# Moving the second layer's K and V context projections ahead of the first attention groups, and onto the scalar engine

A Trainium2 kernel in raw Bass, reviewed for correctness before it was run.

## The reference

~~~python
import numpy as np
import jax
import jax.numpy as jnp
def _softmax(x, axis=-1):
    return jax.nn.softmax(x, axis=axis)
def _gelu(x):
    return jax.nn.gelu(x, approximate=True)
def _silu(x):
    return jax.nn.silu(x)
def _sigmoid(x):
    return jax.nn.sigmoid(x)
def _layernorm(x, axis=-1, eps=1e-05):
    m = jnp.mean(x, axis=axis, keepdims=True)
    v = jnp.var(x, axis=axis, keepdims=True)
    return (x - m) / jnp.sqrt(v + eps)
def _scatter_add(tgt, idx, src, axis=0):
    return tgt.at[idx].add(src)
def _segment_sum(src, seg, n):
    return jax.ops.segment_sum(src, seg, n)
kernel_name = 'mk_xattn_seq_d2_seqx_r4_09ae41'
def setup_inputs(seed: int=0):
    np.random.seed(seed)
    _w = jnp.asarray
    def _rec_inputs():
        import jax
        import jax.numpy as jnp
        _rk = jax.random.key(seed)
        x = 7.22e-05 + 1 * jax.random.normal(jax.random.fold_in(_rk, 1), (2, 1024, 256), jnp.float32)
        _lenS = 1024 - jax.random.randint(jax.random.fold_in(_rk, 7), (2,), 0, max(1, 1024 // 4) + 1, jnp.int32)
        _lenS2 = 77 - jax.random.randint(jax.random.fold_in(_rk, 8), (2,), 0, max(1, 77 // 4) + 1, jnp.int32)
        _ctx_1024P = jax.random.normal(jax.random.fold_in(_rk, 11), (2, 16, 256), jnp.float32)
        _ctx_1024c = jax.random.dirichlet(jax.random.fold_in(_rk, 511), 0.3 * jnp.ones((16,), jnp.float32), (2, 77))
        _ctx_1024t = jnp.einsum('bsk,bkd->bsd', _ctx_1024c, _ctx_1024P)
        _ctx_1024t = _ctx_1024t * jax.lax.rsqrt(jnp.mean(jnp.square(_ctx_1024t)) + 1e-12) * 0.953939
        ctx_1024 = 0.00208318 + 0.999174 * (_ctx_1024t + 0.3 * jax.random.normal(jax.random.fold_in(_rk, 611), (2, 77, 256), jnp.float32))
        return (x, ctx_1024)
    x, ctx_1024 = _rec_inputs()
    def _L0_xattn_setup():
        import jax, jax.numpy as jnp
        import numpy as np
        from functools import partial
        HEADS = 16
        DIM_HEAD = 64
        SCALE = DIM_HEAD ** (-0.5)
        MAX_ALLOWABLE = 256 * 256 * 8
        EPS = 1e-05
        def ln32(x, scale, bias):
            x32 = x.astype(jnp.float32)
            mean = jnp.mean(x32, axis=-1, keepdims=True)
            var = jnp.mean(jnp.square(x32 - mean), axis=-1, keepdims=True)
            y = (x32 - mean) * jax.lax.rsqrt(var + EPS) * scale.astype(jnp.float32) + bias.astype(jnp.float32)
            return y.astype(x.dtype)
        def heads_to_batch(t):
            b, s, d = t.shape
            return t.reshape(b, s, HEADS, d // HEADS).transpose(0, 2, 1, 3).reshape(b * HEADS, s, d // HEADS)
        def batch_to_heads(t):
            bh, s, dh = t.shape
            return t.reshape(bh // HEADS, HEADS, s, dh).transpose(0, 2, 1, 3).reshape(bh // HEADS, s, dh * HEADS)
        def _max_pow2(n):
            i = 1
            while n % 2 == 0:
                i *= 2
                n //= 2
            return i
        def sdpa(q, k, v):
            scores = jnp.einsum('bid,bjd->bij', q, k) * SCALE
            probs = jax.nn.softmax(scores, axis=2)
            return jnp.einsum('bij,bjd->bid', probs, v)
        def lowmem_attention(q, k, v):
            dimprod = q.shape[0] * q.shape[1] * k.shape[1]
            true_divisor = dimprod / MAX_ALLOWABLE
            if true_divisor < 1:
                n_splits = 1
            elif true_divisor >= q.shape[0]:
                n_splits = q.shape[0]
            else:
                nearest_pow2 = 2 ** np.round(np.log2(true_divisor))
                n_splits = int(min(_max_pow2(q.shape[0]), nearest_pow2))
            nq, nk, nv = [h.reshape(n_splits, h.shape[0] // n_splits, h.shape[-2], h.shape[-1]) for h in (q, k, v)]
            outs = jax.lax.scan(lambda c, a: (None, sdpa(*a)), None, (nq, nk, nv))[1]
            return outs.reshape(-1, outs.shape[-2], outs.shape[-1])
        def attention(x, ctx, Wq, Wkv, Wo, bo):
            q = x @ Wq
            k, v = jnp.split(ctx @ Wkv, 2, axis=-1)
            out = lowmem_attention(heads_to_batch(q), heads_to_batch(k), heads_to_batch(v))
            return batch_to_heads(out) @ Wo + bo
        def geglu_ff(x, Wff1, bff1, Wff2, bff2):
            h = x @ Wff1 + bff1
            lin, gelu = jnp.split(h, 2, axis=-1)
            h = lin * (gelu * jax.nn.sigmoid(1.702 * gelu))
            return h @ Wff2 + bff2
        key = jax.random.key(seed)
        ks = jax.random.split(key, 12)
        B, S, D, CTX = (4, 512, 256, 77)
        s = 0.02
        return {'hidden_states': jax.random.normal(ks[0], (B, S, D), jnp.float32), 'context': jax.random.normal(ks[1], (B, CTX, D), jnp.float32), 'Wq1': jax.random.normal(ks[2], (D, D), jnp.float32) * s, 'Wkv1': jax.random.normal(ks[3], (D, 2 * D), jnp.float32) * s, 'Wo1': jax.random.normal(ks[4], (D, D), jnp.float32) * s, 'bo1': jnp.zeros((D,), jnp.float32), 'Wq2': jax.random.normal(ks[5], (D, D), jnp.float32) * s, 'Wkv2': jax.random.normal(ks[6], (D, 2 * D), jnp.float32) * s, 'Wo2': jax.random.normal(ks[7], (D, D), jnp.float32) * s, 'bo2': jnp.zeros((D,), jnp.float32), 'Wff1': jax.random.normal(ks[8], (D, 8 * D), jnp.float32) * s, 'bff1': jnp.zeros((8 * D,), jnp.float32), 'Wff2': jax.random.normal(ks[9], (4 * D, D), jnp.float32) * s, 'bff2': jnp.zeros((D,), jnp.float32), 'ln1_s': jnp.ones((D,), jnp.float32), 'ln1_b': jnp.zeros((D,), jnp.float32), 'ln2_s': jnp.ones((D,), jnp.float32), 'ln2_b': jnp.zeros((D,), jnp.float32), 'ln3_s': jnp.ones((D,), jnp.float32), 'ln3_b': jnp.zeros((D,), jnp.float32)}
    _L0_xattn_all = _L0_xattn_setup()
    _L0_xattn_in = {k: v for k, v in _L0_xattn_all.items() if k in ('Wq1', 'Wkv1', 'Wo1', 'bo1', 'Wq2', 'Wkv2', 'Wo2', 'bo2', 'Wff1', 'bff1', 'Wff2', 'bff2', 'ln1_s', 'ln1_b', 'ln2_s', 'ln2_b', 'ln3_s', 'ln3_b')}
    del _L0_xattn_all
    def _L1_xattn_setup():
        import jax, jax.numpy as jnp
        import numpy as np
        H = 256
        EPS = 1e-08
        def rms_norm(x, w):
            rms = jax.lax.rsqrt(jnp.mean(x * x, axis=-1, keepdims=True) + EPS)
            return w * (x * rms)
        key = jax.random.key(seed)
        ks = jax.random.split(key, 12)
        B, S = (8, 512)
        scale = 1.0 / np.sqrt(H)
        return {'q': jax.random.normal(ks[0], (B, S, H), jnp.float32), 'k': jax.random.normal(ks[1], (B, S, H), jnp.float32), 'v': jax.random.normal(ks[2], (B, S, H), jnp.float32), 'Wq': jax.random.normal(ks[3], (H, H), jnp.float32) * scale, 'bq': jnp.zeros((H,), jnp.float32), 'Wk': jax.random.normal(ks[4], (H, H), jnp.float32) * scale, 'bk': jnp.zeros((H,), jnp.float32), 'Wv': jax.random.normal(ks[5], (H, H), jnp.float32) * scale, 'bv': jnp.zeros((H,), jnp.float32), 'Wfc': jax.random.normal(ks[6], (H, H), jnp.float32) * scale, 'bfc': jnp.zeros((H,), jnp.float32), 'norm_w': jnp.ones((H,), jnp.float32)}
    _L1_xattn_all = _L1_xattn_setup()
    _L1_xattn_in = {k: v for k, v in _L1_xattn_all.items() if k in ('Wq', 'bq', 'Wk', 'bk', 'Wv', 'bv', 'Wfc', 'bfc', 'norm_w')}
    del _L1_xattn_all
    return {'x': x, 'ctx_1024': ctx_1024, 'L0_xattn_Wq1': _L0_xattn_in['Wq1'], 'L0_xattn_Wkv1': _L0_xattn_in['Wkv1'], 'L0_xattn_Wo1': _L0_xattn_in['Wo1'], 'L0_xattn_bo1': _L0_xattn_in['bo1'], 'L0_xattn_Wq2': _L0_xattn_in['Wq2'], 'L0_xattn_Wkv2': _L0_xattn_in['Wkv2'], 'L0_xattn_Wo2': _L0_xattn_in['Wo2'], 'L0_xattn_bo2': _L0_xattn_in['bo2'], 'L0_xattn_Wff1': _L0_xattn_in['Wff1'], 'L0_xattn_bff1': _L0_xattn_in['bff1'], 'L0_xattn_Wff2': _L0_xattn_in['Wff2'], 'L0_xattn_bff2': _L0_xattn_in['bff2'], 'L0_xattn_ln1_s': _L0_xattn_in['ln1_s'], 'L0_xattn_ln1_b': _L0_xattn_in['ln1_b'], 'L0_xattn_ln2_s': _L0_xattn_in['ln2_s'], 'L0_xattn_ln2_b': _L0_xattn_in['ln2_b'], 'L0_xattn_ln3_s': _L0_xattn_in['ln3_s'], 'L0_xattn_ln3_b': _L0_xattn_in['ln3_b'], 'L1_xattn_Wq': _L1_xattn_in['Wq'], 'L1_xattn_bq': _L1_xattn_in['bq'], 'L1_xattn_Wk': _L1_xattn_in['Wk'], 'L1_xattn_bk': _L1_xattn_in['bk'], 'L1_xattn_Wv': _L1_xattn_in['Wv'], 'L1_xattn_bv': _L1_xattn_in['bv'], 'L1_xattn_Wfc': _L1_xattn_in['Wfc'], 'L1_xattn_bfc': _L1_xattn_in['bfc'], 'L1_xattn_norm_w': _L1_xattn_in['norm_w']}
def reference(x, ctx_1024, L0_xattn_Wq1, L0_xattn_Wkv1, L0_xattn_Wo1, L0_xattn_bo1, L0_xattn_Wq2, L0_xattn_Wkv2, L0_xattn_Wo2, L0_xattn_bo2, L0_xattn_Wff1, L0_xattn_bff1, L0_xattn_Wff2, L0_xattn_bff2, L0_xattn_ln1_s, L0_xattn_ln1_b, L0_xattn_ln2_s, L0_xattn_ln2_b, L0_xattn_ln3_s, L0_xattn_ln3_b, L1_xattn_Wq, L1_xattn_bq, L1_xattn_Wk, L1_xattn_bk, L1_xattn_Wv, L1_xattn_bv, L1_xattn_Wfc, L1_xattn_bfc, L1_xattn_norm_w):
    import jax
    import jax.numpy as jnp
    def _L0_xattn_ref(hidden_states, context, Wq1, Wkv1, Wo1, bo1, Wq2, Wkv2, Wo2, bo2, Wff1, bff1, Wff2, bff2, ln1_s, ln1_b, ln2_s, ln2_b, ln3_s, ln3_b):
        import jax, jax.numpy as jnp
        import numpy as np
        from functools import partial
        HEADS = 16
        DIM_HEAD = 64
        SCALE = DIM_HEAD ** (-0.5)
        MAX_ALLOWABLE = 256 * 256 * 8
        EPS = 1e-05
        def ln32(x, scale, bias):
            x32 = x.astype(jnp.float32)
            mean = jnp.mean(x32, axis=-1, keepdims=True)
            var = jnp.mean(jnp.square(x32 - mean), axis=-1, keepdims=True)
            y = (x32 - mean) * jax.lax.rsqrt(var + EPS) * scale.astype(jnp.float32) + bias.astype(jnp.float32)
            return y.astype(x.dtype)
        def heads_to_batch(t):
            b, s, d = t.shape
            return t.reshape(b, s, HEADS, d // HEADS).transpose(0, 2, 1, 3).reshape(b * HEADS, s, d // HEADS)
        def batch_to_heads(t):
            bh, s, dh = t.shape
            return t.reshape(bh // HEADS, HEADS, s, dh).transpose(0, 2, 1, 3).reshape(bh // HEADS, s, dh * HEADS)
        def _max_pow2(n):
            i = 1
            while n % 2 == 0:
                i *= 2
                n //= 2
            return i
        def sdpa(q, k, v):
            scores = jnp.einsum('bid,bjd->bij', q, k) * SCALE
            probs = jax.nn.softmax(scores, axis=2)
            return jnp.einsum('bij,bjd->bid', probs, v)
        def lowmem_attention(q, k, v):
            dimprod = q.shape[0] * q.shape[1] * k.shape[1]
            true_divisor = dimprod / MAX_ALLOWABLE
            if true_divisor < 1:
                n_splits = 1
            elif true_divisor >= q.shape[0]:
                n_splits = q.shape[0]
            else:
                nearest_pow2 = 2 ** np.round(np.log2(true_divisor))
                n_splits = int(min(_max_pow2(q.shape[0]), nearest_pow2))
            nq, nk, nv = [h.reshape(n_splits, h.shape[0] // n_splits, h.shape[-2], h.shape[-1]) for h in (q, k, v)]
            outs = jax.lax.scan(lambda c, a: (None, sdpa(*a)), None, (nq, nk, nv))[1]
            return outs.reshape(-1, outs.shape[-2], outs.shape[-1])
        def attention(x, ctx, Wq, Wkv, Wo, bo):
            q = x @ Wq
            k, v = jnp.split(ctx @ Wkv, 2, axis=-1)
            out = lowmem_attention(heads_to_batch(q), heads_to_batch(k), heads_to_batch(v))
            return batch_to_heads(out) @ Wo + bo
        def geglu_ff(x, Wff1, bff1, Wff2, bff2):
            h = x @ Wff1 + bff1
            lin, gelu = jnp.split(h, 2, axis=-1)
            h = lin * (gelu * jax.nn.sigmoid(1.702 * gelu))
            return h @ Wff2 + bff2
        x = hidden_states
        x = attention(ln32(x, ln1_s, ln1_b), ln32(x, ln1_s, ln1_b), Wq1, Wkv1, Wo1, bo1) + x
        x = attention(ln32(x, ln2_s, ln2_b), context, Wq2, Wkv2, Wo2, bo2) + x
        x = geglu_ff(ln32(x, ln3_s, ln3_b), Wff1, bff1, Wff2, bff2) + x
        return x
    def _L1_xattn_ref(q, k, v, Wq, bq, Wk, bk, Wv, bv, Wfc, bfc, norm_w):
        import jax, jax.numpy as jnp
        import numpy as np
        H = 256
        EPS = 1e-08
        def rms_norm(x, w):
            rms = jax.lax.rsqrt(jnp.mean(x * x, axis=-1, keepdims=True) + EPS)
            return w * (x * rms)
        Q = jnp.einsum('bsh,oh->bso', q, Wq) + bq
        K = jnp.einsum('bsh,oh->bso', k, Wk) + bk
        V = jnp.einsum('bsh,oh->bso', v, Wv) + bv
        scores = jnp.einsum('bqh,bkh->bqk', Q, K) / jnp.sqrt(jnp.float32(H))
        attn = jax.nn.softmax(scores, axis=-1)
        attn_out = jnp.einsum('bqk,bkh->bqh', attn, V)
        out = jnp.einsum('bsh,oh->bso', attn_out, Wfc) + bfc
        return rms_norm(out + q, norm_w)
    x = _L0_xattn_ref(x, ctx_1024, L0_xattn_Wq1, L0_xattn_Wkv1, L0_xattn_Wo1, L0_xattn_bo1, L0_xattn_Wq2, L0_xattn_Wkv2, L0_xattn_Wo2, L0_xattn_bo2, L0_xattn_Wff1, L0_xattn_bff1, L0_xattn_Wff2, L0_xattn_bff2, L0_xattn_ln1_s, L0_xattn_ln1_b, L0_xattn_ln2_s, L0_xattn_ln2_b, L0_xattn_ln3_s, L0_xattn_ln3_b)
    x = _L1_xattn_ref(x, ctx_1024, ctx_1024, L1_xattn_Wq, L1_xattn_bq, L1_xattn_Wk, L1_xattn_bk, L1_xattn_Wv, L1_xattn_bv, L1_xattn_Wfc, L1_xattn_bfc, L1_xattn_norm_w)
    return x
_drawn_inputs = setup_inputs
def setup_inputs(seed=0):
    import zlib
    import numpy as np
    out = dict(_drawn_inputs(seed))
    spreads = {'L0_xattn_bo1': (0.0, 0.425),
     'L0_xattn_bo2': (0.0, 0.398),
     'L0_xattn_bff1': (0.0, 0.525),
     'L0_xattn_bff2': (0.0, 0.334),
     'L0_xattn_ln1_s': (1.0, 0.6),
     'L0_xattn_ln1_b': (0.0, 0.8),
     'L0_xattn_ln2_s': (1.0, 0.6),
     'L0_xattn_ln2_b': (0.0, 2.0),
     'L0_xattn_ln3_s': (1.0, 0.6),
     'L0_xattn_ln3_b': (0.0, 2.0),
     'L1_xattn_bq': (0.0, 1.452),
     'L1_xattn_bk': (0.0, 2.0),
     'L1_xattn_bv': (0.0, 0.411),
     'L1_xattn_bfc': (0.0, 0.41),
     'L1_xattn_norm_w': (1.0, 0.2)}
    factors = {'L0_xattn_Wq1': 8.0,
     'L0_xattn_Wkv1': 5.247,
     'L0_xattn_Wo1': 5.506,
     'L0_xattn_Wq2': 64.0,
     'L0_xattn_Wkv2': 5.093,
     'L0_xattn_Wo2': 5.126}
    for name, (base, spread) in spreads.items():
        noise = np.random.default_rng([zlib.crc32(name.encode()), seed]).standard_normal(out[name].shape)
        drawn = base * np.exp(spread * noise) if base else spread * noise
        out[name] = jnp.asarray(drawn.astype(out[name].dtype))
    for name, factor in factors.items():
        out[name] = (out[name] * factor).astype(out[name].dtype)
    return out
~~~

## The kernel before

This version passed the check below.

Parts that the change does not touch are left out, as marked.

~~~python
from contextlib import ExitStack
import numpy as np
import concourse.bass as bass
from concourse import mybir
F32 = mybir.dt.float32
F32R = mybir.dt.float32r
F16 = mybir.dt.float16
BF16 = mybir.dt.bfloat16
I32 = mybir.dt.int32
ACT = mybir.ActivationFunctionType
ALU = mybir.AluOpType
AX = mybir.AxisListType
P = 128
B, S, D = 2, 1024, 256
T = B * S
NC = D // P
TILES = T // P
BLK = 512
BLOCKS = T // BLK
TPB = BLK // P
H, DH = 16, 16
HG = 4
GROUPS = B * H // HG
GPB = GROUPS // B
KC = S // P
CTX = 77
CTXP = 96
CTXE = CTX + 1
F = 4 * D
FC = F // P
TILE_ROWS, HT = 64, 2
HP = HG // HT
PARTS = 2
RING = 8
RING_2 = 6
HID_RING = 4
FF_LAG = 3
ROWS = 3 * DH
MROW = ROWS
KROWS = ROWS + PARTS
M_UNIT = 2.0 ** -15
BOUND_BITS = 202
SLOTS = 4
SCALE = 64 ** -0.5
L1_SCALE = 1.0 / 16.0
LN_EPS = 1e-5
RMS_EPS = 1e-8
Q_RUNS = ((0, 2), (2, 1))
K_RUNS = ((0, 1), (1, 2))
RUNS = HT * len(Q_RUNS)
HEADS = (0, 2, 1, 3)
COL_LN = 0
COL_FF = 12
COL_BQ, COL_BK, COL_BV = 28, 30, 32
N_COLS = 34
ROW_BO1, ROW_BO2, ROW_BFF2, ROW_W, ROW_BFC = range(5)
def build(nc, a):
    with ExitStack() as ctx:
        ends, sizes = {}, {}
        def sb(name, shape, dt=F32):
            t = ctx.enter_context(nc.sbuf_tensor(name, shape, dt))
# ... lines 62 to 66 left out
        def sem(name):
            return ctx.enter_context(nc.semaphore(name))
        def scratch(name, shape, dt):
            return nc.dram_tensor(name, shape, dt).ap()
# ... lines 71 to 130 left out
        unfit = sb("unfit", [P, 2])
        kT, vT, g1, cb = (sb(n, [P, NC, B * CTX]) for n in ("kT", "vT", "g1", "cb"))
        vw = sb("vw", [P, B, D])
        s1 = probs[:, :, :, :].rearrange("p a b c -> p (a b c)")[:, 0:BLOCKS * TPB * CTX].rearrange(
# ... lines 135 to 138 left out
        ps = ctx.enter_context(nc.psum_tensor("ps", [P, 8, BLK], F32))
        ST, PV, MISC = 4, 6, 7
        ST_RING = (4, 5, 7)
        CHAIN = 2
        x_in = [sem(f"x_in{i}") for i in range(BLOCKS)]
        w_in = {n: sem(f"{n}_in") for n in ("cols", "rows", "wqkv1", "wo1", "w2", "wo2", "wff", "wl1", "ctx", "k2")}
        k_in = [sem(f"k_in{i}") for i in range(SLOTS)]
        q_in = [[sem(f"q_in{h}{i}") for i in range(SLOTS)] for h in range(2)]
# ... lines 147 to 161 left out
        v_full, v_done = sem("v_full"), sem("v_done")
        su_full, su_done = sem("su_full"), sem("su_done")
        w1_hi, w1_lo, w2_split, x_hi_done, x_lo_done, hid_hi_done, hid_lo_done = (
            sem(n) for n in ("w1_hi", "w1_lo", "w2_split", "x_hi_done", "x_lo_done", "hid_hi_done", "hid_lo_done"))
# ... lines 166 to 176 left out
        IDENTS_SET, V_PADS_SET, MASK_SET, EARLY_SET, CONSTS = 5, 7, 8, 10, 17
        block = ctx.enter_context(nc.Block())
        LN1, ATT1, LN2, ATT2, LN3, X3 = range(6)
        LAST = GROUPS - 1
# ... lines 181 to 183 left out
        def rows_of(tile, n):
            return slice(TILE_ROWS * tile, TILE_ROWS * tile + n)
        def max_rows(tile):
            return slice(TILE_ROWS * tile + MROW, TILE_ROWS * tile + KROWS)
        TURNS = [(LN1, blk) for blk in range(BLOCKS)]
        TURNS += [(phase, 2 * b + i) for att, ln in ((ATT1, LN2), (ATT2, LN3)) for b in range(B)
                  for phase in (att, ln) for i in range(2)]
        TURNS += [(X3, blk) for blk in range(BLOCKS)]
        def turn_bank(phase, blk, c):
            if phase == LN1:
                return 2 * (blk % 2) + c
            return c if (phase, blk) == (ATT1, BLOCKS - 1) else CHAIN + c
        def out_bank(k):
            return CHAIN + k % 2 if k < 2 * TILES else WIDE[k % TPB]
        def proj_bank(u):
            return (4 if u < PROJ_2 else CHAIN) + u % 2
        def part(u):
            return part_1[:, u % RING, :, 0:width(u)] if u < PROJ_2 else part_2[:, (u - PROJ_2) % RING_2, :, :]
        def stored(u):
            return part_out[u % RING] if u < PROJ_2 else part2_out[(u - PROJ_2) % RING_2]
        CHAIN_1, CHAIN_2 = 17, 12
        TAIL = (1, 1, 1, 1, 1, 2, 1, 2, 1, 2, 2, 2)
        AHEAD, FIRST_S2 = 6, (0, 1, 0, 1, 0, 1, 0, 1) + (0,) * 8
        UNITS = 8
        def pieces(G, n):
            if G < len(PIECES_1):
                return PIECES_1[G][n]
            return PIECES_2[G - GROUPS // 2][n] if G >= GROUPS // 2 else 0
        PIECES_1 = ((1, 0, 1, 0, 1, 0, 1, 0), (1, 0, 1, 0, 1, 0, 0, 0))
        PIECES_2 = ((0, 0, 0, 0, 0, 0, 0, 1), (1, 0, 1, 0, 1, 0, 1, 0), (1, 0, 1, 0, 1, 0, 1, 0), (1, 0, 1, 0, 1, 0, 0, 0))
        SETUP_UNITS = ((2, 1), (2, 3), (2, 5), (3, 0), (3, 2), (3, 4), (3, 6), (4, 1), (4, 3))
        FF_PIECES = (1, 2, 2, 2, 2, 1, 1, 1)
        assert sum(TAIL) == CHAIN_1 == AHEAD + sum(FIRST_S2) + sum(pieces(G, n) for G in range(4) for n in range(UNITS))
        assert sum(FF_PIECES) == CHAIN_2 == sum(pieces(G, n) for G in range(4, GROUPS) for n in range(UNITS))
        LINEAR, GATE, WIDE = 4, 5, (0, 1, 6, 7)
        def x3_step(n):
            blk, i = divmod(n - FF_LAG - FC, FC)
            return (blk, i) if 0 <= blk < BLOCKS - 1 and n < FC * BLOCKS + FF_LAG else (0, None)
        def chunk_used(eng, n):
            blk, f = divmod(n, FC)
            if f == FC - 1:
                eng.wait_ge(y_full, 2 * TILES + TPB * (blk + 1))
            else:
                eng.wait_ge(narrowed, (FC - 1) * blk + f + 1)
        LEAD = 4
        ON_DVE = 3
        def maxima_split(eng, e):
            eng.wait_ge(m_step, 3 * min(e + 1, ON_DVE))
            if e >= ON_DVE:
                eng.wait_ge(m_parts, 3 * (e + 1 - ON_DVE))
        def st_tile(G, k, h):
            return 64 * G + 4 * k + h
        def st_bank(n):
            return ST_RING[n % len(ST_RING)]
        TURN_1, TURN_0 = 5, 13
        def s_tile(G, j, i):
            return 32 * G + 2 * j + i
        def s_slot(G, j, i):
            shifted = G > 0 and TURN_1 - LEAD <= j < TURN_0 - LEAD
            return (i + shifted) % 2
        def turn_slot(G, k):
            return 1 if k == TURN_0 and G < LAST else 0
        EARLY = 2
        PROJ = [(k, o, blk) for blk in range(2) for k in "qk" for o in range(NC)]
# ... lines 248 to 253 left out
        FIRST_PAIR = 2
        SETUP_1, SETUP_2 = B, 9
        FIRST_TILES = 11
        def first_of(blk):
# ... lines 258 to 274 left out
        def _(eng):
# ... lines 276 to 280 left out
            load_x(0)
            eng.dma_start(cols[:, :], a["cols"]).then_inc(w_in["cols"], 16)
            eng.dma_start(wq1[:, :, :], chunks(a["Wq1"])).then_inc(w_in["wqkv1"], 16)
            eng.dma_start(wkv1[:, :, :], chunks(a["Wkv1"])).then_inc(w_in["wqkv1"], 16)
            for blk in range(1, BLOCKS):
                load_x(blk)
            eng.dma_start(ctxT[:, :, :], chunks(a["ctxT"])).then_inc(w_in["ctx"], 16)
            eng.dma_start(wq2[:, :, :], chunks(a["Wq2"])).then_inc(w_in["w2"], 16)
            eng.dma_start(wkv2[:, :, :], chunks(a["Wkv2"])).then_inc(w_in["w2"], 16)
            for t, n in ((wql, "Wq"), (wkT, "WkT"), (wvT, "WvT"), (wfcT, "WfcT")):
                eng.dma_start(t[:, :, :], chunks(a[n])).then_inc(w_in["wl1"], 16)
            eng.dma_start(rows[:, :, :], a["rows"].partition_broadcast(P)).then_inc(w_in["rows"], 16)
            eng.dma_start(wo1[:, :, :], chunks(a["Wo1"])).then_inc(w_in["wo1"], 16)
            def store_parts(u):
                kind, o, blk = PROJ[u]
                eng.wait_ge(rest_done, u + 1)
                if kind == "k2":
                    dst = k2_d[o]
                elif kind == "k":
                    dst = k_d[NC * (blk // 2) + o, :, :, BLK * (blk % 2):BLK * (blk % 2) + BLK]
                else:
                    dst = {"q": q_d, "q2": q2_d}[kind][blk % 2, NC * (blk // 2) + o]
                eng.dma_start(dst.rearrange("i r n -> r i n"), part(u)).then_inc(stored(u), 16)
            def store_v(t):
                eng.wait_ge(v_done, t + 2)
                b, kc, pair = t // KC, t % KC, t // 2 % 2
                eng.dma_start(v_d[:, kc:kc + 2, GPB * P * b:GPB * P * b + GPB * P],
                              vstage[:, 2 * pair:2 * pair + 2, :, :].rearrange("p t h d -> p t (h d)")).then_inc(v_out[pair], 16)
            def load_stack(dst, src, gg, runs, done):
                for tile in range(HT):
                    at = HG * gg + HP * tile
# ... lines 312 to 352 left out
            load_group(3)
            eng.dma_start(wo2[:, :, :], chunks(a["Wo2"])).then_inc(w_in["wo2"], 16)
            eng.dma_start(wff1[:, :, :], chunks(a["Wff1"])).then_inc(w_in["wff"], 16)
            eng.dma_start(wff2[:, :, :], chunks(a["Wff2"])).then_inc(w_in["wff"], 16)
            for G in range(GROUPS):
                load_max(G, 1)
# ... lines 359 to 410 left out
        def _(eng):
# ... lines 412 to 435 left out
            assert done[0] == CONSTS
            eng.wait_ge(w_in["rows"], 16)
            for n, row in enumerate((ROW_BO1, ROW_BO2, ROW_BFF2)):
                for blk in range(BLOCKS):
                    eng.wait_ge(tok_ready, TPB * (BLOCKS * n + blk + 1))
                    xb = x[:, TPB * blk:TPB * blk + TPB, :]
                    eng.tensor_tensor(xb, xb, rows[:, row:row + 1, :].to_broadcast([P, TPB, D]), ALU.add).then_inc(bias_added, 1)
                if n == 1:
                    eng.wait_ge(w_in["wff"], 32)
                    eng.wait_ge(pv_done, 16 * GROUPS)
                    for f in range(0, FC, 2):
# ... lines 447 to 451 left out
                if n == 0:
                    parts_stored(eng, PROJ_2)
                    for b in range(B):
                        for o in range(NC):
                            for gg in range(2):
                                for tile in range(HT):
                                    for i, m in K_RUNS:
                                        row, at = TILE_ROWS * tile + DH * i, HG * gg + HP * tile
                                        eng.dma_start(k2[row:row + DH * m, b, 2 * o + gg, :, 0:CTX],
                                                      k2_d[o, 0:m, :, CTX * b:CTX * b + CTX].rearrange(
                                                          "i (r h) n -> (i r) h n", r=DH)[:, at:at + HP, :]
                                                      ).then_inc(w_in["k2"], 16)
                    n_m = HG * TPB
                    for at in range(ON_DVE, 2 * GROUPS):
# ... lines 466 to 470 left out
                        hi, lo = (mpart[:, half, 0:PARTS * n_m].rearrange("p (t i n) -> p t i n", t=HT, i=PARTS)[:, :, i, :]
                                  for i in range(PARTS))
                        eng.tensor_scalar(m, mm[:, half, 0:n_m], -M_UNIT, None, ALU.mult).then_inc(m_parts, 1)
                        eng.wait_ge(m_parts, done + 1)
                        eng.tensor_copy(hi, m.rearrange("p (t n) -> p t n", t=HT)).then_inc(m_parts, 1)
# ... lines 476 to 482 left out
        def _(eng):
# ... lines 484 to 589 left out
            turn(LN1, 0)
            eng.wait_ge(w_in["wqkv1"], 32)
            for blk in range(2):
                turned(LN1, blk)
                for i in range(TPB):
                    project(first_of(blk) + i)
                    if blk == 0 and i == 0:
                        eng.wait_ge(tops_read, 1)
                    values(TPB * blk + i)
                    if i == 1:
                        turn(LN1, blk + 1)
            turn(LN1, BLOCKS - 1)
            turned(LN1, BLOCKS - 2)
            eng.wait_ge(pool_step, EARLY_SET)
            tops(1)
            turned(LN1, BLOCKS - 1)
            first_scores = [(j, i) for j in range(FIRST_TILES) for i in range(2)]
            def tile_of_scores():
                if first_scores:
                    scores(0, *first_scores.pop(0))
            for blk in range(2, BLOCKS):
                for i in range(TPB):
                    project(first_of(blk) + i)
                    if TPB * (blk - 2) + i >= FIRST_PAIR:
                        tile_of_scores()
                    values(TPB * blk + i)
                    if TPB * (blk - 2) + i >= FIRST_PAIR:
                        tile_of_scores()
            eng.wait_ge(w_in["ctx"], 16)
            eng.wait_ge(w_in["w2"], 32)
            for u in range(PROJ_K2, PROJ_2):
                project(u)
                tile_of_scores()
            def setup(k, m, n, terms):
                if k < SETUP_1:
                    bank = 6 + k
                    eng.wait_ge(v_done, TILES - 1 + k)
                else:
                    bank = CHAIN + k % 2
                    if k >= SETUP_1 + 2:
                        eng.wait_ge(su_done, k - 1)
                for i, (lhs, rhs) in enumerate(terms):
                    mm_ = eng.matmul(ps[0:m, bank, 0:n], lhs, rhs, start=(i == 0), stop=(i == len(terms) - 1))
                mm_.then_inc(su_full, 1)
            cut = [slice(CTX * b, CTX * b + CTX) for b in range(B)]
            for b in range(B):
                setup(b, CTX, D, [(ctxT[:, c, cut[b]], wkv2[:, c, D:2 * D]) for c in range(NC)])
                tile_of_scores()
            while first_scores:
                tile_of_scores()
                if len(first_scores) == 2 * FIRST_TILES - 18:
                    eng.wait_ge(su_done, SETUP_1)
                    eng.wait_ge(m_step, 3)
                    eng.matmul(ps[0:96, MISC, 0:P], mpart[:, 0, :], identh[:, :], start=True, stop=True).then_inc(m_turned, 1)
            eng.wait_ge(rest_done, PROJ_2)
            def final_setup():
                eng.wait_ge(w_in["wl1"], 64)
                eng.wait_ge(w_in["rows"], 16)
                eng.wait_ge(c_bq, NC)
                eng.wait_ge(rest_done, len(PROJ))
                k = SETUP_1
                for w in (wkT, wvT):
                    for o in range(NC):
                        setup(k, P, B * CTX, [(w[:, c, P * o:P * o + P], ctxT[:, c, :]) for c in range(NC)])
                        k += 1
                        yield
                eng.wait_ge(su_done, SETUP_1 + 2 * NC)
                for o in range(NC):
                    setup(k, P, B * CTX, [(wql[:, c, P * o:P * o + P], kT[:, c, :]) for c in range(NC)])
                    k += 1
                    yield
                setup(k, P, B * CTX, [(bq_wide[:, c, :], kT[:, c, :]) for c in range(NC)])
                k += 1
                yield
                for b in range(B):
                    setup(k, CTX, D, [(vT[:, c, cut[b]], wfcT[:, c, :]) for c in range(NC)]
                          + [(ones[0:1, 0:CTX], rows[0:1, ROW_BFC, :])])
                    k += 1
                    yield
            def chain(n, b):
                att, ln, w = ((ATT1, LN2, wo1), (ATT2, LN3, wo2))[n]
                eng.wait_ge(w_in[("wo1", "wo2")[n]], 16)
                if (n, b) == (0, 0):
                    eng.wait_ge(s_red, 32 * GROUPS)
                if (n, b) == (1, 0):
                    eng.wait_ge(su_done, SETUP_1 + SETUP_2)
                for blk in (2 * b, 2 * b + 1):
                    turn(att, blk)
                    yield
                turned(att, 2 * b + 1)
                for i in range(KC):
                    k = TILES * n + KC * b + i
                    if i >= 2:
                        eng.wait_ge(y_added, k - 1)
                    t = i % TPB
                    for c in range(NC):
                        mm_ = eng.matmul(ps[:, out_bank(k), 0:D], attT[i // TPB][:, c, P * t:P * t + P], w[:, c, :],
                                         start=(c == 0), stop=(c == NC - 1))
                    mm_.then_inc(y_full, 1)
                    yield
                for blk in (2 * b, 2 * b + 1):
                    turn(ln, blk)
                    yield
                    if n == 0:
                        turned(ln, blk)
                        for o in range(NC):
                            project(PROJ_2 + NC * blk + o)
                            yield
                if n == 0:
                    yield
            def scores_t(G, k, h):
                slot = G % SLOTS
# ... lines 702 to 710 left out
            def weigh(G, k):
# ... lines 712 to 720 left out
                mm_.then_inc(pv_done, 1)
            def turn_out(e, bank):
                eng.wait_ge(out_copied, e + 1)
                for t in range(TPB):
                    mm_ = eng.transpose(ps[:, bank, P * t:P * t + P], outT[:, e % 2, P * t:P * t + P], ident[:, :])
                mm_.then_inc(out_turned, 1)
            def turn_max(G, half, bank):
                maxima_split(eng, 2 * G + half)
                eng.matmul(ps[0:96, bank, 0:P], mpart[:, half, :], identh[:, :], start=True, stop=True).then_inc(m_turned, 1)
            def turns(G, k):
                bank = 2 * turn_slot(G, k)
                if G < LAST:
                    eng.wait_ge(s_red, s_tile(G + 1, k - LEAD, 0) - 1)
# ... lines 734 to 737 left out
                if k == TURN_1:
                    if G > 0:
                        turn_out(2 * G - 1, bank)
                    turn_max(G, 1, bank + 1)
                else:
                    turn_out(2 * G, bank)
                    if G < LAST:
                        turn_max(G + 1, 0, bank + 1)
            def step(G, k):
                lead, j = (G, k + 16 - LEAD) if k < LEAD else (G + 1, k - LEAD)
# ... lines 748 to 849 left out
            advance(after_self, AHEAD)
            eng.wait_ge(w_in["k2"], 16 * RUNS * B * GPB)
            for n, count in enumerate(FIRST_S2):
                G, t = divmod(n, KC)
# ... lines 854 to 868 left out
            def widen(n):
# ... lines 870 to 876 left out
                for i, bank, read, full in ((1, GATE, gate_done, ff_gate), (0, LINEAR, hid_done, ff_full)):
                    if n >= 1:
                        eng.wait_ge(read, n)
                    for c in range(NC):
                        wh, wl = (w[:, c, i, f, :] for w in (wff1_hi, wff1_lo))
# ... lines 882 to 958 left out
        def _(eng):
            def turn_copy(phase, blk):
                for c in range(NC):
# ... lines 962 to 967 left out
                    else:
                        i = COL_LN + 4 * (LN1, LN2, LN3).index(phase)
                        eng.activation(xT[:, c, BLK * blk:BLK * blk + BLK], src, ACT.Identity,
                                       scale=cols[:, i + c:i + c + 1], bias=cols[:, i + 2 + c:i + 3 + c]).then_inc(turn_done, 1)
            def high(u):
                n = width(u)
# ... lines 974 to 990 left out
            def widen_cols(n):
                for c in range(NC):
                    i = 2 * NC * n + c
                    eng.activation(wide[:, n, c, :], ones[:, :], ACT.Identity, scale=ln_sq[:, i:i + 1], bias=ln_sq[:, i + NC:i + NC + 1])
            eng.wait_ge(w_in["cols"], 16)
            eng.activation(ln_sq[:, :], cols[:, 0:8], ACT.Square).then_inc(wide_done, 1)
            eng.wait_ge(wide_done, 1)
            widen_cols(0)
            eng.wait_ge(w_in["wqkv1"], 32)
            eng.activation(w_sq[:, :, 0:D], wq1[:, :, :], ACT.Square)
            eng.activation(w_sq[:, :, D:2 * D], wkv1[:, :, 0:D], ACT.Square).then_inc(w_squared, 1)
            turn_copy(LN1, 0)
            eng.wait_ge(pool_step, V_PADS_SET)
            for blk in range(BLOCKS):
                if blk == 2:
                    eng.wait_ge(w_in["w2"], 32)
                    eng.wait_ge(w_in["ctx"], 16)
                    eng.wait_ge(tops_full, 1)
                    widen_cols(1)
                    eng.activation(w_sq[:, :, 0:D], wq2[:, :, :], ACT.Square)
                    eng.activation(w_sq[:, :, D:2 * D], wkv2[:, :, 0:D], ACT.Square)
                    eng.activation(ctx_sq, ctxT[:, :, :], ACT.Square).then_inc(w_squared, 1)
                    turn_copy(LN1, BLOCKS - 1)
                for i in range(TPB):
                    u = first_of(blk) + i
                    high(u)
                    values(TPB * blk + i)
                    if blk < 2 and i == 1:
                        turn_copy(LN1, blk + 1)
            for u in range(PROJ_K2, PROJ_2):
                high(u)
            def max_copy(e, half, bank):
                eng.wait_ge(m_turned, e + 1)
                eng.activation(mT[0:PARTS * HG * TPB, half, :], ps[0:PARTS * HG * TPB, bank, 0:P], ACT.Copy).then_inc(m_copied, 1)
            eng.wait_ge(pool_step, CONSTS)
            for b in range(B):
                eng.wait_ge(su_full, b + 1)
                eng.activation(v2[0:CTX, b, :, :].rearrange("p g (h d) -> p (g h) d", h=HG)[:, :, 0:DH],
                               ps[0:CTX, 6 + b, 0:D].rearrange("p (h d) -> p h d", h=H), ACT.Copy).then_inc(su_done, 1)
            max_copy(0, 0, MISC)
            def chain(n, b):
                att, ln = ((ATT1, LN2), (ATT2, LN3))[n]
                for blk in (2 * b, 2 * b + 1):
                    turn_copy(att, blk)
                    yield
                for _ in range(KC):
                    yield
                u = PROJ_2 + 2 * NC * b
                for blk in (2 * b, 2 * b + 1):
                    turn_copy(ln, blk)
                    yield
                    if n == 0:
                        for o in range(NC):
                            high(u)
                            u += 1
                            yield
                if n == 0:
                    yield
            def exps(G, k, h):
                n = st_tile(G, k, h)
                eng.wait_ge(st_full, n + 1)
                if h == 0 and 16 * G + k >= 2:
                    eng.wait_ge(pv_done, 16 * G + k - 1)
                eng.activation(probs[:, k % 2, HEADS[h], :], ps[:, st_bank(n), :], ACT.Exp, scale=unfit[:, 0:1]).then_inc(exp_done, 1)
            def out_copy(e):
                eng.wait_ge(pv_done, 8 * e + 8)
                eng.wait_ge(out_turned, EARLY + e - 1)
                eng.activation(outT[:, e % 2, :], ps[:, PV, :], ACT.Copy).then_inc(out_copied, 1)
            def step(G, k):
                if k == 1 and G > 0:
# ... lines 1061 to 1117 left out
            advance(after_self, AHEAD)
            for n, count in enumerate(FIRST_S2):
                if divmod(n, KC) == (1, 3):
                    max_copy_2(0)
# ... lines 1122 to 1127 left out
            for n in range(6):
                cross_unit(GROUPS, n)
                if n == 0:
                    parts_stored(eng, len(PROJ))
                    eng.wait_ge(w_in["wff"], 32)
                    eng.wait_ge(st_full, 64 * GROUPS + UNITS * GROUPS)
                    w1_high(0)
# ... lines 1135 to 1144 left out
            for n in range(FC * BLOCKS):
# ... lines 1146 to 1150 left out
                eng.activation(gate[:, n % 2, :], ps[:, GATE, :], ACT.Gelu_apprx_sigmoid,
                               bias=cols[:, i:i + 1]).then_inc(gate_done, 1)
                if n >= 1:
                    hid_high(n - 1)
# ... lines 1155 to 1201 left out
        def _(eng):
# ... lines 1203 to 1212 left out
            def finish_norm():
                for _ in under_way[0]:
                    pass
            def root_steps(v, y, w, h, scale, e, ready=None):
                for out, ops in ((w, (v, scale, e, ALU.mult, ALU.add)), (h, (w, -0.5, None, ALU.mult)),
                                 (y.bitcast(I32), (w.bitcast(I32), -0.5, float(0x5F3759DF), ALU.mult, ALU.add))):
# ... lines 1219 to 1258 left out
            def reduce_tile(G, j, i):
# ... lines 1260 to 1265 left out
                dst = mm[:, half, :].rearrange("p (i a x) -> p i a x", i=2, a=HT)[:, i, :, jj]
                eng.tensor_reduce(dst, ps[:, 2 * slot:2 * slot + 2, :], AX.X, ALU.max).then_inc(s_red, 1)
            def split_max(done, s, n):
                hi, lo = (mpart[:, s, 0:PARTS * n].rearrange("p (t i n) -> p t i n", t=HT, i=PARTS)[:, :, i, :] for i in range(PARTS))
                m = mm[:, s, 0:n].rearrange("p (t n) -> p t n", t=HT)
                eng.tensor_scalar(hi, m, -M_UNIT, None, ALU.mult).then_inc(m_step, 1)
                eng.wait_ge(m_step, done + 1)
                eng.scalar_tensor_tensor(out=lo, in0=m, scalar=-M_UNIT, in1=hi,
# ... lines 1274 to 1329 left out
            def first_reduces():
                for j in range(FIRST_TILES):
                    for i in range(2):
                        reduce_tile(0, j, i)
                        if (j, i) == (7, 1):
                            maxima(0, 0)
                        yield
            first_tiles = first_reduces()
            for blk in range(2, BLOCKS):
# ... lines 1339 to 1345 left out
            for u in range(PROJ_K2, PROJ_2):
                remainder(u)
                next(first_tiles)
            def add(n, i):
                k = TILES * n + i
                eng.wait_ge(y_full, k + 1)
                eng.wait_ge(bias_added, BLOCKS * n + i // TPB + 1)
                eng.tensor_tensor(x[:, i, :], ps[:, out_bank(k), 0:D], x[:, i, :], ALU.add).then_inc(y_added, 1)
            def chain(n, b):
                for _ in range(2):
                    yield
                for i in range(KC):
                    blk, t = divmod(KC * b + i, TPB)
                    add(n, KC * b + i)
                    tick()
                    if t > 0:
# ... lines 1362 to 1371 left out
                    tick()
                    yield
                    tick()
                u = PROJ_2 + 2 * NC * b
                for i in range(2):
                    if i > 0:
                        finish_norm()
                    yield
                    if n == 0:
                        for o in range(NC):
                            remainder(u)
                            u += 1
                            yield
                if n == 0:
                    yield
            def step(G, k):
                lead, j = (G, k + 16 - LEAD) if k < LEAD else (G + 1, k - LEAD)
# ... lines 1389 to 1396 left out
                    for i in range(2):
                        reduce_tile(lead, j, i)
                if k == LEAD - 1:
                    maxima(G, 1)
                if k == LEAD + 7 and G < LAST:
                    maxima(G + 1, 0)
            def attended(e, bank):
                G, half = divmod(e, 2)
                eng.wait_ge(out_turned, EARLY + e + 1)
                v = ps[:, bank, :].rearrange("p (t h d) -> p t h d", t=TPB, h=HG)
                r = rec[:, half, :].rearrange("p (t h) -> p t h", t=TPB)
                eng.reciprocal(r, v[:, :, :, DH]).then_inc(rec_done, 1)
                eng.wait_ge(rec_done, e + 1)
                pair, gg = divmod(G % GROUPS, 2)
                n = TPB * P
                start = 2 * n * pair + n * half
                dst = by_group[:, start:start + n].rearrange("p (t x) -> p t x", t=TPB)[:, :, 64 * gg:64 * gg + 64]
                eng.tensor_tensor(dst.rearrange("p t (h d) -> p t h d", h=HG), v[:, :, :, 0:DH],
                                  r.unsqueeze(3).to_broadcast([P, TPB, HG, DH]), ALU.mult).then_inc(att_done, 1)
            by_group = tok[:, :, :].rearrange("p t d -> p (t d)")
            for _ in first_tiles:
                pass
            tail = chain(0, 0)
            for G in range(GROUPS):
                for k in range(16):
                    step(G, k)
                    if G == LAST and k >= LEAD:
                        advance(tail, TAIL[k - LEAD])
            attended(2 * GROUPS - 1, 0)
            def final_setup():
                k = [SETUP_1]
                def read(m, n):
                    k[0] += 1
                    eng.wait_ge(su_full, k[0])
                    return ps[0:m, CHAIN + (k[0] - 1) % 2, 0:n]
                for dst, c0 in ((kT, COL_BK), (vT, COL_BV)):
                    for o in range(NC):
                        eng.tensor_scalar(dst[:, o, :], read(P, B * CTX), cols[:, c0 + o:c0 + o + 1], None, ALU.add).then_inc(su_done, 1)
                        yield
                for o in range(NC):
                    eng.tensor_copy(g1[:, o, :], read(P, B * CTX)).then_inc(su_done, 1)
                    yield
                eng.tensor_copy(cb[:, 0, :], read(P, B * CTX)).then_inc(su_done, 1)
                yield
                eng.wait_ge(pool_step, CONSTS)
                for b in range(B):
                    eng.tensor_copy(vw[0:CTX, b, :], read(CTX, D)).then_inc(su_done, 1)
                    yield
            def w1_low(f):
                lo, w, hi = (v[:, :, :, f, :] for v in (wff1_lo, wff1_v, wff1_hi))
                eng.wait_ge(w1_hi, f + 1)
                eng.tensor_tensor(lo, w, hi.bitcast(F32), ALU.subtract).then_inc(w1_lo, 1)
            def x_low(blk):
                cut = slice(BLK * blk, BLK * blk + BLK)
                eng.wait_ge(x_hi_done, blk + 1)
                eng.tensor_tensor(x_lo[:, :, cut], xT[:, :, cut], x_hi[blk % 2][:, :, :].bitcast(F32), ALU.subtract).then_inc(x_lo_done, 1)
            def reduce_2(G, m):
                n = KC // 2 * G + m
                eng.wait_ge(s2_full, n + 1)
                half, t0 = divmod(2 * m, TPB)
                dst = mm[:, G % 2, :].rearrange("p (a f q t) -> p a f q t", a=HT, f=2, q=HP)[:, :, half, :, t0:t0 + 2]
                eng.tensor_reduce(dst, ps[:, 0:HT, 0:HG * CTXE].rearrange("p a (q t n) -> p a q t n", q=HP, t=2)[:, :, :, :, 0:CTX],
                                  AX.X, ALU.max).then_inc(s2_red, 1)
                tick()
                if m == KC // 2 - 1:
                    eng.wait_ge(s2_red, KC // 2 * (G + 1))
                    split_max(3 * ON_DVE + 2 * G, G % 2, 32)
            def attended_2(G, half):
                attended(2 * GROUPS + 2 * G + half, MISC)
# ... lines 1466 to 1474 left out
            advance(after_self, AHEAD)
            for n, count in enumerate(FIRST_S2):
                if n % 2 == 0:
                    reduce_2(*divmod(n // 2, KC // 2))
# ... lines 1479 to 1481 left out
            for G in range(GROUPS):
                for n in range(UNITS):
                    cross_unit(G, n)
                    if (G, n) in SETUP_UNITS:
                        next(fillers)
                    advance(after_self if G < GPB else after_cross, pieces(G, n))
# ... lines 1488 to 1495 left out
            def hidden(n):
# ... lines 1497 to 1502 left out
                eng.scalar_tensor_tensor(out=hid[:, n % 2, :], in0=ps[:, LINEAR, :],
                                         scalar=cols[:, COL_FF + f:COL_FF + f + 1], in1=gate[:, n % 2, :],
                                         op0=ALU.add, op1=ALU.mult).then_inc(hid_done, 1)
            def hid_low(n):
                eng.wait_ge(hid_hi_done, n + 1)
                eng.tensor_tensor(hid_lo[:, n % HID_RING, :], hid[:, n % 2, :], hid_hi[:, n % HID_RING, :].bitcast(F32),
                                  ALU.subtract).then_inc(hid_lo_done, 1)
            def l1_max(blk):
                b = blk // 2
                eng.wait_ge(l_full, blk + 1)
                eng.tensor_tensor(s1[:, blk, :, :], ps[:, CHAIN, 0:TPB * CTX].rearrange("p (t n) -> p t n", t=TPB),
                                  cb[:, 0:1, CTX * b:CTX * b + CTX].to_broadcast([P, TPB, CTX]), ALU.add).then_inc(l_added, 1)
                eng.wait_ge(l_added, blk + 1)
                eng.tensor_reduce(m1[:, blk, :], s1[:, blk, :, :], AX.X, ALU.max).then_inc(l_max, 1)
                eng.wait_ge(l_max, 2 * blk + 1)
                eng.tensor_scalar(nm1[:, blk, :], m1[:, blk, :], -L1_SCALE, None, ALU.mult).then_inc(l_max, 1)
            def l1_residual(blk):
                eng.wait_ge(l_exp, TPB * (blk + 1))
                link(eng.reciprocal(r1[:, blk, :], sum1[:, blk, :]))
                for t in range(TPB):
                    n = TPB * blk + t
                    eng.wait_ge(l_pv, n + 1)
                    eng.scalar_tensor_tensor(out=x[:, n, :], in0=ps[:, WIDE[t], 0:D], scalar=r1[:, blk, t:t + 1],
                                             in1=x[:, n, :], op0=ALU.mult, op1=ALU.add).then_inc(l_y, 1)
            def l1_root(blk):
                eng.wait_ge(l_sq, TPB * (blk + 1))
# ... lines 1529 to 1565 left out
def kernel(**inputs):
# ... lines 1567 to 1592 left out
    aps = {n[3:]: nc.dram_tensor(n, t.shape, mybir.dt.from_np(t.dtype), kind="ExternalInput").ap()
           for n, t in arrays.items()}
    aps["out"] = nc.dram_tensor("out", (B, S, D), F32, kind="ExternalOutput").ap()
# ... lines 1596 to 1599 left out
~~~

## The change

The four products that give `kT` and `vT` need only the context and the second layer's weights, so they do not have to wait for the cross-attention phase. The change issues them right after the two `v2` setups, among the first score tiles, in PSUM banks 6 and 7. ScalarE now reads them out with the bias folded into an Identity activation. The later setup list shrinks from nine entries to five, which takes four reads off VectorE and spreads the remaining work more thinly.

~~~diff
--- before.py
+++ after.py
@@ -210,9 +210,10 @@
                 return PIECES_1[G][n]
             return PIECES_2[G - GROUPS // 2][n] if G >= GROUPS // 2 else 0
         PIECES_1 = ((1, 0, 1, 0, 1, 0, 1, 0), (1, 0, 1, 0, 1, 0, 0, 0))
         PIECES_2 = ((0, 0, 0, 0, 0, 0, 0, 1), (1, 0, 1, 0, 1, 0, 1, 0), (1, 0, 1, 0, 1, 0, 1, 0), (1, 0, 1, 0, 1, 0, 0, 0))
-        SETUP_UNITS = ((2, 1), (2, 3), (2, 5), (3, 0), (3, 2), (3, 4), (3, 6), (4, 1), (4, 3))
+        SETUP_UNITS = ((2, 1), (2, 4), (3, 0), (3, 4), (4, 1))
+        SETUP_EARLY = 4
         FF_PIECES = (1, 2, 2, 2, 2, 1, 1, 1)
         assert sum(TAIL) == CHAIN_1 == AHEAD + sum(FIRST_S2) + sum(pieces(G, n) for G in range(4) for n in range(UNITS))
         assert sum(FF_PIECES) == CHAIN_2 == sum(pieces(G, n) for G in range(4, GROUPS) for n in range(UNITS))
         LINEAR, GATE, WIDE = 4, 5, (0, 1, 6, 7)
@@ -621,40 +622,37 @@
                 project(u)
                 tile_of_scores()
             def setup(k, m, n, terms):
                 if k < SETUP_1:
-                    bank = 6 + k
                     eng.wait_ge(v_done, TILES - 1 + k)
                 else:
-                    bank = CHAIN + k % 2
-                    if k >= SETUP_1 + 2:
-                        eng.wait_ge(su_done, k - 1)
+                    eng.wait_ge(su_done, k - 1)
+                bank = (6 if k < SETUP_1 + SETUP_EARLY else CHAIN) + k % 2
                 for i, (lhs, rhs) in enumerate(terms):
                     mm_ = eng.matmul(ps[0:m, bank, 0:n], lhs, rhs, start=(i == 0), stop=(i == len(terms) - 1))
                 mm_.then_inc(su_full, 1)
             cut = [slice(CTX * b, CTX * b + CTX) for b in range(B)]
             for b in range(B):
                 setup(b, CTX, D, [(ctxT[:, c, cut[b]], wkv2[:, c, D:2 * D]) for c in range(NC)])
                 tile_of_scores()
+            eng.wait_ge(w_in["wl1"], 64)
+            for i, w in enumerate((wkT, wvT)):
+                for o in range(NC):
+                    setup(SETUP_1 + NC * i + o, P, B * CTX, [(w[:, c, P * o:P * o + P], ctxT[:, c, :]) for c in range(NC)])
+                    if o == 0:
+                        tile_of_scores()
             while first_scores:
-                tile_of_scores()
                 if len(first_scores) == 2 * FIRST_TILES - 18:
-                    eng.wait_ge(su_done, SETUP_1)
+                    eng.wait_ge(su_done, SETUP_1 + SETUP_EARLY)
                     eng.wait_ge(m_step, 3)
                     eng.matmul(ps[0:96, MISC, 0:P], mpart[:, 0, :], identh[:, :], start=True, stop=True).then_inc(m_turned, 1)
+                tile_of_scores()
             eng.wait_ge(rest_done, PROJ_2)
             def final_setup():
-                eng.wait_ge(w_in["wl1"], 64)
                 eng.wait_ge(w_in["rows"], 16)
                 eng.wait_ge(c_bq, NC)
                 eng.wait_ge(rest_done, len(PROJ))
-                k = SETUP_1
-                for w in (wkT, wvT):
-                    for o in range(NC):
-                        setup(k, P, B * CTX, [(w[:, c, P * o:P * o + P], ctxT[:, c, :]) for c in range(NC)])
-                        k += 1
-                        yield
-                eng.wait_ge(su_done, SETUP_1 + 2 * NC)
+                k = SETUP_1 + SETUP_EARLY
                 for o in range(NC):
                     setup(k, P, B * CTX, [(wql[:, c, P * o:P * o + P], kT[:, c, :]) for c in range(NC)])
                     k += 1
                     yield
@@ -1026,8 +1024,14 @@
             for b in range(B):
                 eng.wait_ge(su_full, b + 1)
                 eng.activation(v2[0:CTX, b, :, :].rearrange("p g (h d) -> p (g h) d", h=HG)[:, :, 0:DH],
                                ps[0:CTX, 6 + b, 0:D].rearrange("p (h d) -> p h d", h=H), ACT.Copy).then_inc(su_done, 1)
+            for i, (dst, c0) in enumerate(((kT, COL_BK), (vT, COL_BV))):
+                for o in range(NC):
+                    k = SETUP_1 + NC * i + o
+                    eng.wait_ge(su_full, k + 1)
+                    eng.activation(dst[:, o, :], ps[:, 6 + k % 2, 0:B * CTX], ACT.Identity,
+                                   bias=cols[:, c0 + o:c0 + o + 1]).then_inc(su_done, 1)
             max_copy(0, 0, MISC)
             def chain(n, b):
                 att, ln = ((ATT1, LN2), (ATT2, LN3))[n]
                 for blk in (2 * b, 2 * b + 1):
@@ -1423,17 +1427,13 @@
                     if G == LAST and k >= LEAD:
                         advance(tail, TAIL[k - LEAD])
             attended(2 * GROUPS - 1, 0)
             def final_setup():
-                k = [SETUP_1]
+                k = [SETUP_1 + SETUP_EARLY]
                 def read(m, n):
                     k[0] += 1
                     eng.wait_ge(su_full, k[0])
                     return ps[0:m, CHAIN + (k[0] - 1) % 2, 0:n]
-                for dst, c0 in ((kT, COL_BK), (vT, COL_BV)):
-                    for o in range(NC):
-                        eng.tensor_scalar(dst[:, o, :], read(P, B * CTX), cols[:, c0 + o:c0 + o + 1], None, ALU.add).then_inc(su_done, 1)
-                        yield
                 for o in range(NC):
                     eng.tensor_copy(g1[:, o, :], read(P, B * CTX)).then_inc(su_done, 1)
                     yield
                 eng.tensor_copy(cb[:, 0, :], read(P, B * CTX)).then_inc(su_done, 1)
~~~

## The check

The check is the build for the chip, then a run in the instruction-level simulator with its race detector on. The run must end, and the outputs must be finite and agree with the reference within bounds. The ways it can end:

A. it passes
B. a data race: two accesses to the same memory (SBUF, PSUM or DRAM) that nothing orders, a PSUM bank conflict among them
C. a semaphore race: a wait that different increments can meet, or an increment or clear that is not ordered with a wait and can change what the wait sees
D. deadlock or hang: instructions wait on each other for ever, whether the build finds the cycle, the simulator stops, or the run times out
E. NaN or inf turns up in an output or on the way
F. wrong values: finite, but they differ from the reference by more than the check allows
G. a read of memory that was never written or still holds another tile's data, or an access out of bounds
H. the build refuses the kernel: no space, an operand or instruction that the hardware rules do not allow, or a check of the builder such as low-precision accumulation
I. the chip stops the program with an error

## The review, before the run

**Setup numbering.** `SETUP_1 = 2`, `SETUP_EARLY = 4` and `SETUP_2 = 9`, so k runs from 0 to 10. ScalarE increments `su_done` for k = 0..5: two `v2` copies, then four Identity activations. VectorE increments it for k = 6..10: two `g1`, one `cb`, two `vw`. The total of 11 matches `eng.wait_ge(su_done, SETUP_1 + SETUP_2)` in `chain(1, 0)`. Both `final_setup` generators start at 6 and yield five times, and `SETUP_UNITS` has five entries.

**Banks 6 and 7.** TensorE uses `6 + k % 2` for k < 6. ScalarE reads banks `6 + b` and `6 + k % 2` after `su_full >= k + 1`, so the two agree.
- Reuse is guarded by `eng.wait_ge(su_done, k - 1)`. For k = 2 it waits for 1, so bank 6 has been read. For k = 3 it waits for 2, for k = 4 for 3, for k = 5 for 4.
- The first maximum's product into `MISC` (7) waits for `SETUP_1 + SETUP_EARLY` = 6, so all six reads are over.
- `weigh` into `PV` (6) and the `ST_RING` use of bank 7 come later in TensorE's order.
- The values tiles that held these banks are covered by `v_done >= 15` and `>= 16`, as before.

**Banks 2 and 3.** k = 6..10 use `CHAIN + k % 2` = 2, 3, 2, 3, 2. VectorE's `read` gives the same from `k[0] - 1`. k = 6 and 7 are now the first users after the chain. They inherit the protection that k = 2 and 3 had: `rest_done >= len(PROJ)`, and no chain pieces between G = 2 and unit (4, 7). The last setup is at (4, 1).

**Two engines on `su_done`.** VectorE's first increment needs `su_full` 7. TensorE issues that only after it has waited for `su_done >= 6`, so the two engines' increments never mix. The k = 7 wait (6) is ScalarE's alone, and the k = 8 wait (7) needs VectorE's first.

**Removed waits.** The `su_done` wait of 6 before `g1` is gone, but TensorE has already passed a wait for 6 at the maximum's product. `wl1 >= 64` moved earlier and covers all four weights, including `wql` and `wfcT`. Those loads are issued at the start with no compute wait shown before them.

**The rearranged score loop.** This is the likeliest place for a hang. There are 22 tiles. Six iterations take 12, the two k2 projections take 2, and the `v2` setups take 2. The old loop therefore began with 6 left and fired when 4 remained. The new setups take 2 more (`if o == 0`), so the loop begins with exactly 4. The test now precedes the pop, so it fires on the first trip, once. Eighteen tiles are issued by then; `maxima(0, 0)` needs the one at (7, 1), the sixteenth, so `m_step >= 3` can be met.

**Cycles.** ScalarE waits for `su_full` 3..6 before `max_copy`. TensorE waits for `su_done` from activations that precede `max_copy`. `pool_step >= CONSTS` gates the first `v2` copy as before, and TensorE meets that dependence only two tiles earlier. Unit (2, 4) is new, but both engines take fillers from the same list, and (3, 4) was used before.

**Operands.** `cols` was awaited at ScalarE's start, and columns 30..33 lie inside `N_COLS = 34`. All 128 partitions and 154 columns are written before they are read. The ScalarE page of the Trainium skill gives scale and bias as one fp32 fused multiply-add and lists identity among the most tightly bounded functions, so the result should match VectorE's add closely. Shapes are unchanged and no buffer is added.

**Least trusted.** `kT` and `vT` are now live much earlier, and some definitions are not shown. `ctx_sq` is a view of the same shape whose storage is unseen. If it shared `kT`, its reader `tops(1)` precedes setup 2 on TensorE, and ScalarE's write waits for `su_full` 3, so that case is ordered too. A share with some other early scratch cannot be excluded from the text.

Chances: A 88%, B 4%, C 1%, D 3%, E 0.5%, F 2%, G 0.5%, H 0.7%, I 0.3%.

Forecast: A

## The result

The version passed the check. It also gave the right result on a Trainium2 chip.

## An earlier try

An earlier version of this change deadlocked:

~~~text
DeadlockException: Deadlock detected!
simulate(): machine quiescent with 53 timeline(s) still parked — deadlock:
  core 0 I-1001: parked on DeviceAcquire { device: Engine { engine: PE, component: WAIT_STAGE }, role: OTHER, parts: DeviceParts { mask: 65535, mode: 0 } }
  core 0 I-1002: parked on DeviceAcquire { device: Engine { engine: PE, component: ISSUE_QUEUE }, role: OTHER, parts: DeviceParts { mask: 65535, mode: 0 } }
  core 0 I-1002: parked on DeviceAcquire { device: Engine { engine: PE, component: WAIT_STAGE }, role: OTHER, parts: DeviceParts { mask: 65535, mode: 0 } }
  core 0 I-177: parked on SemWait { wait: SyncWait { sync_type: semaphore, id: 195, ant_name: Some("m_copied"), wait_mode: sem_ge_imm, wait_value: Some(1), wait_reg: None }, receive_overhead_ns: 0 }
  core 0 I-564: parked on SemWait { wait: SyncWait { sync_type: semaphore, id: 197, ant_name: Some("m_read"), wait_mode: sem_ge_imm, wait_value: Some(1), wait_reg: None }, receive_overhead_ns: 8 }
  core 0 I-5785: parked on SemWait { wait: SyncWait { sync_type: semaphore, id: 194, ant_name: Some("m_turned"), wait_mode: sem_ge_imm, wait_value: Some(1), wait_reg: None }, receive_overhead_ns: 8 }
[cut]
~~~

From that version to this one:

~~~diff
--- before.py
+++ after.py
@@ -632,25 +632,26 @@
                 mm_.then_inc(su_full, 1)
             cut = [slice(CTX * b, CTX * b + CTX) for b in range(B)]
             for b in range(B):
                 setup(b, CTX, D, [(ctxT[:, c, cut[b]], wkv2[:, c, D:2 * D]) for c in range(NC)])
                 tile_of_scores()
             eng.wait_ge(w_in["wl1"], 64)
             for i, w in enumerate((wkT, wvT)):
                 for o in range(NC):
                     setup(SETUP_1 + NC * i + o, P, B * CTX, [(w[:, c, P * o:P * o + P], ctxT[:, c, :]) for c in range(NC)])
-                    tile_of_scores()
+                    if o == 0:
+                        tile_of_scores()
             while first_scores:
-                tile_of_scores()
                 if len(first_scores) == 2 * FIRST_TILES - 18:
                     eng.wait_ge(su_done, SETUP_1 + SETUP_EARLY)
                     eng.wait_ge(m_step, 3)
                     eng.matmul(ps[0:96, MISC, 0:P], mpart[:, 0, :], identh[:, :], start=True, stop=True).then_inc(m_turned, 1)
+                tile_of_scores()
             eng.wait_ge(rest_done, PROJ_2)
             def final_setup():
                 eng.wait_ge(w_in["rows"], 16)
                 eng.wait_ge(c_bq, NC)
                 eng.wait_ge(rest_done, len(PROJ))
                 k = SETUP_1 + SETUP_EARLY
                 for o in range(NC):
                     setup(k, P, B * CTX, [(wql[:, c, P * o:P * o + P], kT[:, c, :]) for c in range(NC)])
                     k += 1
~~~

## Which parts matter

Each of these was run through the same check:

- the change without its part at lines 625 to 630 (from `bank = 6 + k`) of the kernel before: failed with a data race ("PsumBankConflict: PSUM bank conflict (core 0): DVE READ(ps) and the earlier PE WRITE(ps) both use PSUM bank 2, partitions 0-31, and nothing orders them: the earlier instruction is PE instruction #146 and engine DVE is only synchronized with PE instructions through #144. Two engines may not access one 2048-byte PSUM bank within the same 32-partition quadrant at the same time, reads included and whether or not their bytes overlap (here partitions 0-127 on PE and 0-127 on DVE): the bank is one single-ported RAM per partition and the hardware does not arbitr")
- the change without its part at lines 638 to 646 (from `while first_scores:`) of the kernel before: deadlocked ("DeadlockException: Deadlock detected! / simulate(): machine quiescent with 57 timeline(s) still parked — deadlock: /   core 0 I-177: parked on SemWait { wait: SyncWait { sync_type: semaphore, id: 195, ant_name: Some("m_copied"), wait_mode: sem_ge_imm, wait_value: Some(1), wait_reg: None }, receive_overhead_ns: 0 }")
- the change without its part at lines 1030 to 1030 (from `max_copy(0, 0, MISC)`) of the kernel before: deadlocked ("DeadlockException: Deadlock detected! / simulate(): machine quiescent with 26 timeline(s) still parked — deadlock: /   core 0 I-177: parked on SemWait { wait: SyncWait { sync_type: semaphore, id: 195, ant_name: Some("m_copied"), wait_mode: sem_ge_imm, wait_value: Some(1), wait_reg: None }, receive_overhead_ns: 0 }")

## Why

**What the change needs.** Four products move into the stretch where TensorE issues the first score tiles. They need banks nobody is using, a reader that frees those banks, and a score loop that still issues the first maximum's product.

**The score loop.** The first product that increments `m_turned` is emitted only on a trip where `len(first_scores) == 2 * FIRST_TILES - 18`, that is 22 − 18 = 4. Before the loop, six trips pop two tiles each (12). The `k2` projections pop one each, two by `k2_d[o]` with o in `range(NC)`; the list itself is not printed. The two `v2` setups pop 2.

- The old loop began with 6 left, popped first, and tested true at 4.
- `if o == 0` lets only two of the four new setups pop, so the new loop begins with 4. The test now precedes the pop, so it is true on the first trip.
- The earlier try popped after all four and kept the pop first. It began with 2, tested at 1 and 0, and never issued the product.

The trace of that try shows a wait on `m_turned` for 1, as in `max_copy(0, 0, MISC)`, and waits on `m_copied` and `m_read` for 1. In ScalarE's order `max_copy` precedes the later exponentials. TensorE's next increment of `m_turned` is in `turn_max`, inside the group loop. Queued PE instructions are also parked, but the wait at their head is cut from the trace.

`if o == 0` and the moved test are both needed by this count: either alone begins or tests below 4. Neither was run alone.

**The banks.** During these tiles VectorE reduces `ps[:, 2 * slot:2 * slot + 2, :]`, which is banks 0–1 or 2–3. `CHAIN` is 2, so the old formula would put the early products in score banks. The run without the new bank and `su_done` wait lines failed this way, with a conflict between a DVE read and a PE write on bank 2. The new line `bank = (6 if k < SETUP_1 + SETUP_EARLY else CHAIN) + k % 2` uses 6 and 7.

Reuse of 6 and 7 is ordered by `eng.wait_ge(su_done, k - 1)`: k = 4 waits for 3, which includes the read of k = 2 in the same bank. Before the product into `MISC` (7), `eng.wait_ge(su_done, SETUP_1 + SETUP_EARLY)` waits for all six reads. With only `SETUP_1` there, ScalarE's read of k = 5 in bank 7 would be unordered with the product; not run on its own.

**The reader.** ScalarE's four Identity activations bring `su_done` from 2 to 6. Without them the run deadlocked. By the code, k = 3 passes at 2, and k = 4 waits for 3. That setup stands before the maximum's product in TensorE's order, and ScalarE's `max_copy` waits for the product. VectorE cannot help, since its first increment waits for `su_full` 7.

**The run without lines 638 to 646** also deadlocked, with `m_copied` parked. If that restores the text without the early setups, ScalarE waits for `su_full` 3 ahead of `max_copy`, and TensorE's next setup comes much later. If only the loop is restored, the count passes 4 untested. The printed line does not say which, but the range starts at the unchanged `while first_scores:` line, as the range 1030 to 1030 starts at the line after its insertion, which points to the first.

**Not settled.** No run isolates the order of ScalarE's and VectorE's increments on `su_done`. By the code, TensorE waits for 6 before it issues k = 6.

## On a chip

This version also gave the right result on a Trainium2 chip, so the simulator's verdict is borne out for that run. The Trainium skill's page "PSUM — Partial Sum Buffer" says that the hardware does not arbitrate two engines on one bank and quadrant, so the orders on banks 6 and 7 must hold at any timing; that they do rests on the waits in the code. Whether the change is faster is shown by nothing here.

## The review in hindsight

The review was right. The deciding step was the count in the score loop, which it named as the likeliest place for a hang: "so the loop begins with exactly 4. The test now precedes the pop, so it fires on the first trip, once." The earlier try failed exactly there. Its walk over `su_done` for k = 2 to 5 matches the bank and activation lines that the other runs show to be needed.

One small gap: it showed that banks 6 and 7 are free and never said why 2 and 3 would not do at that moment. `reduce_tile` reads `2 * slot:2 * slot + 2`, so they hold score tiles then. This did not affect the forecast.

## What to carry to other kernels

When work is inserted into a stretch that also consumes a list, recount the list wherever code tests its length for equality: a test that is stepped over drops an instruction silently, and the waiters on its semaphore can park. When work moves earlier, check its banks against what is live at the new place, since a bank that was free in the old phase may hold another engine's operand. Move the reader with the writer, and check that the increments that free a bank stand ahead, in the reader's own order, of anything that waits for the writer's later work.
